# A change to a kernel

A Trainium2 kernel in raw Bass. Each change is traced through the code before it is run; then its result is given, and at the end why.

## The inputs

The reference program's inputs, by name, type and shape:

~~~text
L0_attn_x: float32 [8, 256, 128]
L0_attn_Wq: float32 [128, 128]
L0_attn_bq: float32 [128]
L0_attn_Wk: float32 [128, 128]
L0_attn_bk: float32 [128]
L0_attn_Wv: float32 [128, 128]
L0_attn_bv: float32 [128]
L0_attn_Wo: float32 [128, 128]
L0_attn_bo: float32 [128]
L0_ffn_gate_w: float32 [16, 128]
L0_ffn_w1: float32 [16, 128, 512]
L0_ffn_w2: float32 [16, 512, 128]
L1_attn_Wq: float32 [128, 128]
L1_attn_bq: float32 [128]
L1_attn_Wk: float32 [128, 128]
L1_attn_bk: float32 [128]
L1_attn_Wv: float32 [128, 128]
L1_attn_bv: float32 [128]
L1_attn_Wo: float32 [128, 128]
L1_attn_bo: float32 [128]
L1_ffn_W1: float32 [128, 512]
L1_ffn_b1: float32 [512]
L1_ffn_W2: float32 [512, 128]
L1_ffn_b2: float32 [128]
~~~

## The kernel

This version passes the check below. Parts that the changes do not touch are left out, as marked.

~~~python
from contextlib import ExitStack
import concourse.bass as bass
from concourse import mybir
F32 = mybir.dt.float32
BF16 = mybir.dt.bfloat16
U32 = mybir.dt.uint32
ALU = mybir.AluOpType
ACT = mybir.ActivationFunctionType
AX_X = mybir.AxisListType.X
P = 128
BATCH, SEQ, DM = 8, 256, 128
HEADS = 16
HD = DM // HEADS
HV = HD + 1
TILES = BATCH * SEQ // P
TOKENS = TILES * P
CH = 4
CHUNKS = TILES // CH
CT = CH * P
KT = SEQ // P
GROUPS = 4
JH = HEADS // GROUPS
ITERS = BATCH * GROUPS
VW = JH * HV
TOPU = 27
ROUNDS = 4
MASKED = 1024.0
SCALE = HD ** -0.5
EPS = 1e-5
NEG = -3.0e38
EXPERTS, HID = 16, 512
HC = HID // P
CAP = 160
CAPH = CAP // 2
SLOTS = EXPERTS * CAP
RING = 8
XB = 4
ER = TILES * EXPERTS
PARTS = 3
STACK = PARTS * PARTS * HD
def build(nc, x, w0, bqk0, bv0, bo0, gate, w1, w2, w5, bqk1, bv1, bo1, ffw1, ffb1, ffw2, ffb2,
          ident_d, neg_ident_d, hmask_d, cos_d, sin_d, triu_d, rev_d, spill_d, out):
    with ExitStack() as ctx:
        def sb(name, shape, dt=F32):
            return ctx.enter_context(nc.sbuf_tensor(name, shape, dt))
        def sem(name):
            return ctx.enter_context(nc.semaphore(name))
        def pair(name):
            return [sem(f"{name}0"), sem(f"{name}1")]
        dispatched = nc.dram_tensor("dispatched", (SLOTS + TOKENS, DM), F32, kind="Internal").ap()
        parts_d = nc.dram_tensor("parts_d", (BATCH, 2, PARTS, HD, HEADS * SEQ), BF16, kind="Internal").ap()
        expert_out = nc.dram_tensor("expert_out", (SLOTS, DM), F32, kind="Internal").ap()
# ... lines 53 to 84 left out
        qk_all = sb("qk_all", [P, 2, TOKENS])
        q_st = sb("q_st", [P, JH, SEQ])
        v_all = sb("v_all", [P, TILES, GROUPS, VW])
        v_st = sb("v_st", [P, KT, JH, 32])
        ot_sb = sb("ot_sb", [P, SEQ])
        top = sb("top", [P, 2, 4, 8 * ROUNDS])
        peak = sb("peak", [P, 2, 4])
        rest = sb("rest", [P, 4, SEQ])
        mask = sb("mask", [P, 2, 4, SEQ])
        k_st = sb("k_st", [P, JH, SEQ])
        neg_ident = sb("neg_ident", [P, P])
        row_max = sb("row_max", [P, 4, 2])
        negm = sb("negm", [P, 2, 4])
        s_sb = sb("s_sb", [P, 2, 4, SEQ])
        e_sb = sb("e_sb", [P, 2, 4, SEQ])
        pt_sb = sb("pt_sb", [P, 2, 2, KT, SEQ])
        recip = sb("recip", [P, KT, JH])
        hT = sb("hT", [P, 2, HC, CT])
        parts = [hT[:, s].rearrange("p c n -> p (c n)").bitcast(BF16).rearrange("p (a i n) -> p a i n", i=2, n=CT) for s in range(2)]
        left = s_sb[:, 0].rearrange("p u n -> p (u n)").rearrange("p (i n) -> p i n", i=2)
        q_parts = q_st[:, 0:JH // 2, :].rearrange("p j n -> p (j n)").bitcast(BF16).rearrange("p (j n) -> p j n", j=JH)
        logits = sb("logits", [P, TILES, EXPERTS])
        rt = sb("rt", [P, 4, TILES, EXPERTS])
# ... lines 108 to 115 left out
        ps = ctx.enter_context(nc.psum_tensor("ps", [P, 8, 512], F32))
# ... lines 117 to 132 left out
        k_staged = sem("k_staged")
        top_step = sem("top_step")
        peak_done, tops_done, mask_go = sem("peak_done"), sem("tops_done"), sem("mask_go")
        masked = sem("masked")
        max_done = sem("max_done")
        neg_done = pair("neg_done")
        exp_done = pair("exp_done")
        scores_saved = sem("scores_saved")
        probs_T = pair("probs_T")
        pt_done = pair("pt_done")
        pt_done_v = sem("pt_done_v")
# ... lines 144 to 169 left out
        stored = sem("stored")
        block = ctx.enter_context(nc.Block())
        ps_q, ps_k, ps_v, ps_qr, ps_kr = (ps[:, i, :] for i in range(2, 7))
        ps_down = ps[:, 3, :]
        def ps_T(m):
            return ps[:, m % 2, :]
        def ps_qkv0(c):
            own, other = c % 2, 1 - c % 2
            return [ps[:, i, :] for i in ((2, 3, 4) if c == 0 else (other, own, other))]
        def ps_out(L):
            return ps[:, 2 if L else 1, :]
        ps_logits = ps[:, 0, 0:CH * EXPERTS]
        ps_scores0 = ps[:, 2:4, :].rearrange("p a (b n) -> p (a b) n", b=KT)
        def ps_scores(hp):
            return ps[:, 2 * hp:2 * hp + 2, :].rearrange("p a (b n) -> p (a b) n", b=KT)
        ps_o = ps[:, 6, 0:SEQ]
        ps_ctx = ps[:, 7, 0:SEQ]
        def staggered(a, b):
            order = [(a, 0), (a, 1)] + [e for c in range(2, CHUNKS) for e in ((a, c), (b, c - 2))]
            return order + [(b, CHUNKS - 2), (b, CHUNKS - 1)]
        IN0 = [("qkv0", c) for c in range(CHUNKS)]
        OUT0 = [e for c in range(CHUNKS) for e in (("out0", c), ("gates", c))]
        IN1 = [("qkv1", c) for c in range(CHUNKS)]
        OUT1 = staggered("out1", "mlp")
        AT = {e: m for m, e in enumerate(IN0 + OUT0 + IN1 + OUT1)}
        LEAD = 3
        OUT_LAG = 3
        OUT_AT = [(c + 1) * ITERS // CHUNKS - 1 + OUT_LAG for c in range(CHUNKS - 1)]
        LOOPS = list(zip([LEAD] + [i + 2 for i in OUT_AT], OUT_AT + [ITERS]))
        NORMS = {"qkv0": 0, "gates": 1, "qkv1": 2, "mlp": 3}
        @block.sync
        def _(sp):
            rows = x.rearrange("b (t p) d -> p (b t) d", p=P)
            for c in range(CHUNKS):
                sp.dma_start(x_sb[:, c * CH:(c + 1) * CH, :], rows[:, c * CH:(c + 1) * CH, :]).then_inc(x_in[c], 16)
            for dst, src in ((ident[:], ident_d), (neg_ident[:], neg_ident_d), (hmask[:], hmask_d), (wqkvo[0][:], w0), (bqk[0][:], bqk0),
                             (bv_b[0][:], bv0.partition_broadcast(P)), (bo_b[0][:], bo0.partition_broadcast(P))):
                sp.dma_start(dst, src).then_inc(consts_in, 16)
            for dst, src in ((wqkvo[1][:], w5), (bqk[1][:], bqk1), (bv_b[1][:], bv1.partition_broadcast(P)),
                             (bo_b[1][:], bo1.partition_broadcast(P)), (cos_t[:], cos_d), (sin_t[:], sin_d)):
                sp.dma_start(dst, src).then_inc(late_in, 16)
            for dst, src in ((gate_sb[:], gate), (triu[:], triu_d), (rev[:], rev_d), (spill[:], spill_d)):
                sp.dma_start(dst, src).then_inc(route_in, 16)
            for dst, src in ((ffw1_sb[:], ffw1), (ffw2_sb[:], ffw2.rearrange("(c p) d -> p c d", p=P)),
                             (ffb1_sb[:], ffb1), (ffb2_b[:], ffb2.partition_broadcast(P))):
                sp.dma_start(dst, src).then_inc(ff_in, 16)
            for r in range(RING):
                sp.dma_start(w1_ring[:, r], w1[r]).then_inc(w_in[r], 16)
                sp.dma_start(w2_ring[:, r], w2[r].rearrange("(c p) d -> p c d", p=P)).then_inc(w_in[r], 16)
            sp.wait_ge(setup_dve, 2)
            sp.dma_start(dispatched[0:SLOTS, :].rearrange("(a p) d -> p a d", p=P), zero_rows[:].unsqueeze(1).to_broadcast([P, SLOTS // P, DM])).then_inc(zeroed, 16)
            sp.wait_ge(scattered, 16 * TILES)
            def load_rows(i, s):
                e0 = i * RING + s * XB
                sp.dma_start(xg[:, s], dispatched[bass.ds(e0 * CAP, XB * CAP), :].rearrange("(a p) d -> p a d", p=CAPH))\
                    .then_inc(xg_in[s], 16)
            def store_rows(i, r):
                e = i * RING + r
                sp.wait_ge(y_saved, i * RING + r + 1)
                sp.dma_start(expert_out[bass.ds(e * CAP, CAP), :].rearrange("(a p) d -> p a d", p=CAPH), y_sb[:, r])\
                    .then_inc(y_out, 16)
# ... lines 231 to 239 left out
            for c in range(CHUNKS):
                sp.wait_ge(part_made, PARTS * (c + 1))
                for b in (2 * c, 2 * c + 1):
# ... lines 243 to 247 left out
                    if b >= 2:
                        sp.wait_ge(scores_done[1], 2 * GROUPS * (b - 1))
                    if b:
                        sp.wait_ge(stack_in, 16 * 4 * b)
# ... lines 252 to 262 left out
            sp.wait_ge(stored, 16 * CHUNKS)
        @block.gpsimd
        def _(pool):
            nc.gpsimd.memset(neg_half[:], -0.5).then_inc(setup_done, 1)
            nc.gpsimd.memset(v_st[:], 0.0).then_inc(setup_done, 1)
            nc.gpsimd.memset(v_all[:], 1.0).then_inc(setup_done, 1)
            def rstd(n, c):
                pool.wait_ge(ln_step, (CH + 1) * (n * CHUNKS + c + 1))
                if n == 0 and c == 0:
                    pool.wait_ge(setup_done, 1)
                cs = slice(c * CH, (c + 1) * CH)
                nc.gpsimd.tensor_tensor(ln_rstd[:, cs], ln_ve[:, cs], neg_half[:, cs], ALU.pow).then_inc(rstd_done, 1)
            def add_bias(n, c, bias):
                pool.wait_ge(normed, CH * (n * CHUNKS + c + 1))
                xs = x_sb[:, c * CH:(c + 1) * CH, :]
                nc.gpsimd.tensor_tensor(xs, xs, bias[:].unsqueeze(1).to_broadcast([P, CH, DM]), ALU.add).then_inc(bias_added, 1)
            def spread(dst, i, it, hp):
                b, g = it // GROUPS, it % GROUPS
                src = qk_all[:, i, bass.ds(b * SEQ, SEQ)].unsqueeze(1).to_broadcast([P, 2, SEQ])
                m = hmask[:, bass.ds(g * JH + 2 * hp, 2)].unsqueeze(2).to_broadcast([P, 2, SEQ])
                return nc.gpsimd.tensor_tensor(dst[:, 2 * hp:2 * hp + 2, :], src, m, ALU.mult)
            def stage_q(it, hp):
                if it is not first:
                    pool.wait_ge(scores_done[0], 2 * it + hp - 1)
                spread(q_st, 0, it, hp).then_inc(q_staged[0], 1)
            def stack_row(it):
                return it // GROUPS % 2 * (2 * HEADS) + it % GROUPS * JH
            def stage_stacked(it, hp):
                if hp == 0:
                    pool.wait_ge(stack_in, 16 * 4 * (it // GROUPS + 1))
                if it is not first:
                    pool.wait_ge(scores_done[1], 2 * it + hp - 1)
                nc.gpsimd.tensor_copy(q_parts[:, 2 * hp:2 * hp + 2, :], stack[:, bass.ds(stack_row(it) + 2 * hp, 2), :])\
                    .then_inc(q_staged[1], 1)
            def leave(c, a):
                pool.wait_ge(part_made, PARTS * c + a + 1)
                whole = qk_all[:, :, c * CT:(c + 1) * CT] if a == 0 else left
                nc.gpsimd.tensor_tensor(left, whole, parts[c % 2][:, a], ALU.subtract).then_inc(left_made, 1)
            def stage_k(it, hp):
                if it is not first:
                    pool.wait_ge(probs_T[0], 2 * (2 * it + hp - 1))
                spread(k_st, 1, it, hp).then_inc(k_staged, 1)
            def masks(it, hp):
                n = 2 * it + hp
                pool.wait_ge(peak_done, n + 1)
                if it is not first:
                    pool.wait_ge(probs_T[0], 2 * (n - 1))
                pool.wait_ge(tops_done, 4 * n + 4)
                pool.sem_inc(mask_go, 1)
                for u in range(4):
                    nc.gpsimd.tensor_scalar(mask[:, hp, u, :], s_sb[:, hp, u, :], top[:, hp, u, TOPU - 1:TOPU], peak[:, hp, u:u + 1],
                                            ALU.is_lt, ALU.add).then_inc(masked, 1)
            def stage_v(L, it):
                b, g = it // GROUPS, it % GROUPS
                if it is not first:
                    pool.wait_ge(pv_done[L], 2 * it)
                nc.gpsimd.tensor_copy(
                    v_st[:, :, :, 0:HV],
                    v_all[:, bass.ds(b * KT, KT), bass.ds(g, 1), :].rearrange("p t a (j d) -> p t (a j) d", d=HV),
                ).then_inc(v_staged[L], 1)
            first = 0
            def serve0():
                pool.wait_ge(q_saved[0], 1)
                pool.wait_ge(k_saved[0], 1)
                pool.wait_ge(v_saved[0], CH)
                pool.wait_ge(setup_done, 3)
                def half(it, hp, values, following):
                    if following is not None:
                        stage_q(following, hp)
                    stage_k(it, hp)
                    if values is not None and hp == 0:
                        stage_v(0, values)
                    masks(it, hp)
                def step(it):
                    half(it, 0, it - 1, it + 1)
                    half(it, 1, it - 1, it + 1)
                stage_q(first, 0)
                stage_q(first, 1)
                for it in range(LEAD):
                    for hp in range(2):
                        n = 2 * it + hp
                        half(it, hp, it - 1 if it else None, it + 1)
                        if n + 2 < CHUNKS:
                            rstd(0, n + 2)
                        if n < CHUNKS:
                            add_bias(0, n, bo_b[0])
                pool.wait_ge(q_saved[0], CHUNKS)
                pool.wait_ge(k_saved[0], CHUNKS)
                pool.wait_ge(v_saved[0], TILES)
                for c, (start, end) in enumerate(LOOPS):
                    with pool.Fori(start, min(end, ITERS - 1)) as it:
                        step(it)
                    if c < len(OUT_AT):
                        step(end)
                        rstd(1, c)
                        step(end + 1)
                half(ITERS - 1, 0, ITERS - 2, None)
                half(ITERS - 1, 1, ITERS - 2, None)
                stage_v(0, ITERS - 1)
            def serve1():
                pool.wait_ge(q_saved[1], CHUNKS)
                pool.wait_ge(v_saved[1], TILES)
                def step(it, values):
                    stage_stacked(it, 0)
                    stage_stacked(it, 1)
                    if values is not None:
                        stage_v(1, values)
                step(first, None)
                step(1, first)
                done = 2
                for c in range(1, CHUNKS):
                    for a in range(PARTS):
                        step(done + a, done + a - 1)
                        if a:
                            leave(c, a - 1)
                    end = ITERS if c == CHUNKS - 1 else c * ITERS // CHUNKS
                    with pool.Fori(done + PARTS, end) as it:
                        step(it, it - 1)
                    done = end
                stage_v(1, ITERS - 1)
            rstd(0, 0)
            rstd(0, 1)
            pool.wait_ge(consts_in, 16 * 7)
            serve0()
            rstd(1, CHUNKS - 1)
            pool.wait_ge(zeroed, 16)
            pool.wait_ge(slots_ready, 2)
            for t in range(TILES):
                pool.indirect_dma_start(dispatched[:, :], bass.IndirectOffsetOnAxis(slot_idx[:, t:t + 1], 0),
                                        xn_all[:, t, :], None).then_inc(scattered, 16)
            for r in range(RING):
                pool.wait_ge(ey_done, r + 1)
# ... lines 395 to 398 left out
            for t in range(TILES):
                pool.indirect_dma_start(xn_all[:, t, :], None, expert_out[:, :],
                                        bass.IndirectOffsetOnAxis(back_idx[:, t:t + 1], 0)).then_inc(gathered[t // CH], 16)
            for c in range(CHUNKS):
# ... lines 403 to 417 left out
        def _(act):
            def save_rowsT(use, c):
                m = AT[use, c]
                act.wait_ge(rows_T, m + 1)
                nc.scalar.activation(rowsT[:, m % 2, :], ps_T(m), ACT.Copy).then_inc(rowsT_saved, 1)
            def save_q(c):
                act.wait_ge(proj_done[0], 3 * c + 1)
                nc.scalar.activation(qk_all[:, 0, c * CT:(c + 1) * CT], ps_qkv0(c)[0], ACT.Identity, bias=bqk[0][:, 0:1]).then_inc(q_saved[0], 1)
            def save_rope_q(c):
                if c:
                    act.wait_ge(q_saved[1], c)
                for i, p in enumerate((ps_q, ps_qr)):
                    act.wait_ge(proj_done[1], 5 * c + 1 + i)
                    nc.scalar.activation(rope_t[:, i, 0, :], p, ACT.Identity, bias=bqk[1][:, 2 * i:2 * i + 1]).then_inc(rope_q, 1)
            def part(c, a):
                if a == 0:
                    act.wait_ge(q_saved[1], c + 1)
                    act.wait_ge(k_saved[1], c + 1)
                    if c >= 2:
                        act.wait_ge(parts_out, 16 * 4 * PARTS * (c - 1))
                else:
                    act.wait_ge(left_made, (PARTS - 1) * c + a)
                whole = qk_all[:, :, c * CT:(c + 1) * CT] if a == 0 else left
                nc.scalar.activation(parts[c % 2][:, a], whole, ACT.Copy).then_inc(part_made, 1)
            def save_logits(c):
                act.wait_ge(logits_done, c + 1)
                nc.scalar.activation(logits[:, c * CH:(c + 1) * CH, :], ps_logits.rearrange("p (t e) -> p t e", e=EXPERTS),
                                     ACT.Copy).then_inc(logits_saved, 1)
            def save_hidden(c):
                for i in range(2):
                    act.wait_ge(h_done, HC * c + i + 1)
                    nc.scalar.activation(hT[:, c % 2, i, :], ps[:, 4 + i, :], ACT.Relu, bias=ffb1_sb[:, i:i + 1]).then_inc(h_saved_a, 1)
            after = {"qkv0": save_q, "gates": save_logits, "qkv1": save_rope_q, "mlp": save_hidden}
            def walk(entries):
                save_rowsT(*entries[0])
                for e, following in zip(entries, entries[1:] + [None]):
                    if following:
                        save_rowsT(*following)
                    if e[0] in after:
                        after[e[0]](e[1])
                    if e == ("qkv1", 1):
                        for a in range(PARTS):
                            part(0, a)
            def exps(L, it, hp):
                n = 2 * it + hp
                act.wait_ge(neg_done[L], n + 1)
                if it is not first:
                    act.wait_ge(probs_T[L], 2 * (2 * it + hp - 2) + 2)
                src = ps_scores(hp)
                for u in range(4):
                    nc.scalar.activation(e_sb[:, hp, u, :], src[:, u, :], ACT.Exp,
                                         bias=negm[:, hp, u:u + 1], scale=SCALE).then_inc(exp_done[L], 1)
            def save_scores(it, hp):
                act.wait_ge(scores_done[0], 2 * it + hp + 1)
                if it is not first:
                    act.wait_ge(masked, 4 * (2 * it + hp - 1))
                nc.scalar.activation(s_sb[:, hp], ps_scores0, ACT.Copy).then_inc(scores_saved, 1)
            def top_exps(it, hp):
                n = 2 * it + hp
                for jj in range(2):
                    act.wait_ge(probs_T[0], 2 * n + jj + 1)
                    if it is not first:
                        act.wait_ge(pv_done[0], n - 1)
                    nc.scalar.activation(pt_sb[:, hp, jj].rearrange("p a n -> p (a n)"), ps[:, 4 + jj, :], ACT.Exp, scale=SCALE)\
                        .then_inc(pt_done[0], 1)
            def attention0():
                def first_half(it):
                    save_scores(it, 0)
                    if it is not first:
                        top_exps(it - 1, 0)
                    if it is not first and it is not second:
                        save_ot(0, it - 2)
                def second_half(it):
                    save_scores(it, 1)
                    if it is not first:
                        top_exps(it - 1, 1)
                second = 1
                for n in range(2 * LEAD):
                    (second_half if n % 2 else first_half)(n // 2)
                    if 1 <= n - 1 < CHUNKS:
                        save_rowsT("qkv0", n - 1)
                        save_q(n - 1)
                for c, (start, end) in enumerate(LOOPS):
                    with act.Fori(start, end) as it:
                        first_half(it)
                        second_half(it)
                    if c < len(OUT_AT):
                        first_half(end)
                        second_half(end)
                        save_rowsT("out0", c)
                        first_half(end + 1)
                        second_half(end + 1)
                        save_rowsT("gates", c)
                        save_logits(c)
# ... lines 512 to 515 left out
            def save_pt(it, hp):
                n = 2 * it + hp
                act.wait_ge(probs_T[1], 2 * n + 1)
                if it is not first:
                    act.wait_ge(pv_done[1], n - 1)
                nc.scalar.activation(pt_sb[:, hp, 0].rearrange("p a n -> p (a n)"), ps[:, 4, :], ACT.Copy).then_inc(pt_done[1], 1)
            def save_ot(L, it):
                act.wait_ge(pv_done[L], 2 * it + 2)
                if it is not first:
                    act.wait_ge(ctx_T[L], it)
                nc.scalar.activation(ot_sb[:], ps_o, ACT.Copy).then_inc(ot_saved[L], 1)
            first = 0
            def attention1():
                def step(it, prev, before_prev):
                    if before_prev is not None:
                        save_ot(1, before_prev)
                    exps(1, it, 0)
                    if prev is not None:
                        save_pt(prev, 1)
                    exps(1, it, 1)
                    save_pt(it, 0)
                step(first, None, None)
                step(1, first, None)
                done = 2
                for c in range(1, CHUNKS):
                    for a in range(PARTS):
                        step(done + a, done + a - 1, done + a - 2)
                        part(c, a)
                    end = ITERS if c == CHUNKS - 1 else c * ITERS // CHUNKS
                    with act.Fori(done + PARTS, end) as it:
                        step(it, it - 1, it - 2)
                    done = end
                save_ot(1, ITERS - 2)
                save_pt(ITERS - 1, 1)
# ... lines 550 to 559 left out
            def save_y(e):
                act.wait_ge(ey_done, e + 1)
                if e >= RING:
                    act.wait_ge(y_out, 16 * (e - RING + 1))
                nc.scalar.activation(y_sb[:, e % RING].rearrange("p a d -> p (a d)"),
                                     ps[0:CAPH, 6 + e % 2, 0:2 * DM], ACT.Copy).then_inc(y_saved, 1)
# ... lines 566 to 580 left out
        def _(pe):
            first = 0
            def turn_rows(use, c):
                m = AT[use, c]
                if use in NORMS:
                    pe.wait_ge(normed, CH * (NORMS[use] * CHUNKS + c + 1))
                if m >= 2:
                    pe.wait_ge(rowsT_saved, m - 1)
                for t in range(CH):
                    mm = nc.tensor.transpose(ps_T(m)[:, t * P:(t + 1) * P], xn_all[:, c * CH + t, :], ident[:])
                mm.then_inc(rows_T, 1)
            def qkv(L, c, rT, tile):
                w = wqkvo[L]
                if L and c:
                    pe.wait_ge(q_saved[1], c)
                    pe.wait_ge(k_saved[1], c)
# ... lines 597 to 609 left out
            def project(L, c, tile):
                if L and c:
                    pe.wait_ge(res_done[1], c)
                for t in range(CH):
                    mm = nc.tensor.matmul(ps_out(L)[:, t * P:(t + 1) * P], tile(t), wqkvo[L][:, 3, :], start=True, stop=True)
                mm.then_inc(out_done[L], 1)
            def gates(c, tile):
                for t in range(CH):
                    mm = nc.tensor.matmul(ps_logits[:, t * EXPERTS:(t + 1) * EXPERTS], tile(t), gate_sb[:], start=True, stop=True)
                mm.then_inc(logits_done, 1)
            def beside(use, c):
                if use == "qkv0":
                    pe.wait_ge(k_saved[0], c)
                    pe.wait_ge(v_saved[0], CH * c)
                elif use == "out0":
                    if c:
                        pe.wait_ge(logits_saved, c)
                    pe.wait_ge(ctx_done[0], (c + 1) * ITERS // CHUNKS)
                elif use == "gates":
                    pe.wait_ge(res_done[0], c + 1)
                turn_rows(use, c)
                product(use, c)
            def mlp(c, rT):
                for i in range(HC):
                    if c:
                        pe.wait_ge(h_saved_a if i < 2 else h_saved_v, 2 * c)
                    nc.tensor.matmul(ps[:, 4 + i, :], ffw1_sb[:, i * P:(i + 1) * P], rT, start=True, stop=True).then_inc(h_done, 1)
                if c:
                    mlp_down(c - 1)
                if c == CHUNKS - 1:
                    mlp_down(c)
            def mlp_down(c):
                pe.wait_ge(h_saved_a, 2 * c + 2)
                pe.wait_ge(h_saved_v, 2 * c + 2)
                if c:
                    pe.wait_ge(added, c)
                for t in range(CH):
                    for i in range(HC):
                        mm = nc.tensor.matmul(ps_down[:, t * P:(t + 1) * P], hT[:, c % 2, i, t * P:(t + 1) * P], ffw2_sb[:, i, :],
                                              start=(i == 0), stop=(i == HC - 1))
                mm.then_inc(ff_done, 1)
# ... lines 651 to 654 left out
                def tile(t):
                    return rT[:, t * P:(t + 1) * P]
# ... lines 657 to 664 left out
            def walk(entries):
                turn_rows(*entries[0])
                for e, following in zip(entries, entries[1:] + [None]):
                    if following:
                        turn_rows(*following)
                    product(*e)
            def scores(L, it, hp):
# ... lines 672 to 681 left out
                for jj in range(2):
                    if L == 0:
                        q, k = q_st, qk_all[:, 1, bass.ds(b * SEQ, SEQ)]
                    else:
                        q = q_parts
                        k = stack[:, bass.ds(b % 2 * (2 * HEADS) + HEADS + it % GROUPS * JH + 2 * hp + jj, 1), :].rearrange("p a n -> p (a n)")
                    for qt in range(KT):
                        mm = nc.tensor.matmul(dst[:, 2 * jj + qt, :], q[:, 2 * hp + jj, qt * P:(qt + 1) * P], k, start=True, stop=True)
                mm.then_inc(scores_done[L], 1)
            def masked_scores(it, hp):
                n = 2 * it + hp
                b = it // GROUPS
                pe.wait_ge(k_staged, n + 1)
                for jj in range(2):
                    if not (it is first and hp == 0):
                        pe.wait_ge(pt_done[0], 2 * n + jj - 1)
                    pe.wait_ge(masked, 4 * n + 2 * jj + 2)
                    for kt in range(KT):
                        out = ps[:, 4 + jj, kt * SEQ:(kt + 1) * SEQ]
                        nc.tensor.matmul(out, k_st[:, 2 * hp + jj, kt * P:(kt + 1) * P], qk_all[:, 0, bass.ds(b * SEQ, SEQ)],
                                         start=True, stop=False, skip_group_check=True)
                        for qt in range(KT):
                            mm = nc.tensor.matmul(out[:, qt * P:(qt + 1) * P], mask[:, hp, 2 * jj + qt, kt * P:(kt + 1) * P], neg_ident[:],
                                                  start=False, stop=(qt == KT - 1), skip_group_check=True)
                    mm.then_inc(probs_T[0], 1)
            def turn(L, it, hp):
                n = 2 * it + hp
                for jj in range(2):
                    pe.wait_ge(exp_done[L], 4 * n + 2 * jj + 2)
                    if not (it is first and hp == 0):
                        pe.wait_ge(pt_done_v if jj else pt_done[1], n)
                    for kt in range(KT):
                        for qt in range(KT):
                            mm = nc.tensor.transpose(ps[:, 4 + jj, kt * SEQ + qt * P:kt * SEQ + (qt + 1) * P],
                                                     e_sb[:, hp, 2 * jj + qt, kt * P:(kt + 1) * P], ident[:])
                    mm.then_inc(probs_T[L], 1)
            def sum_values(L, it, hp):
                n = 2 * it + hp
# ... lines 720 to 725 left out
                else:
                    pe.wait_ge(pt_done[1], n + 1)
                    pe.wait_ge(pt_done_v, n + 1)
                for kt in range(KT):
                    for jj in range(2):
                        j = 2 * hp + jj
                        mm = nc.tensor.matmul(ps_o[32 * j:32 * j + 32, :], v_st[:, kt, j, :], pt_sb[:, hp, jj, kt, :],
                                              start=(kt == 0), stop=(kt == KT - 1), skip_group_check=True)
                mm.then_inc(pv_done[L], 1)
            def turn_back(L, it):
                pe.wait_ge(ot_saved[L], it + 1)
                if it is not first:
                    pe.wait_ge(ctx_done[L], it)
                for qt in range(KT):
                    mm = nc.tensor.transpose(ps_ctx[:, qt * P:(qt + 1) * P], ot_sb[:, qt * P:(qt + 1) * P], ident[:])
                mm.then_inc(ctx_T[L], 1)
            def attention0():
                def first_half(it):
                    scores(0, it, 0)
                    masked_scores(it - 1, 0)
                    if it is not second:
                        sum_values(0, it - 2, 1)
                def second_half(it):
                    scores(0, it, 1)
                    masked_scores(it - 1, 1)
                    sum_values(0, it - 1, 0)
                    if it is not second:
                        turn_back(0, it - 2)
# ... lines 754 to 765 left out
                pe.wait_ge(route_in, 16 * 4)
                for c, (start, end) in enumerate(LOOPS):
                    with pe.Fori(start, end) as it:
                        first_half(it)
                        second_half(it)
                    if c < len(OUT_AT):
                        first_half(end)
                        second_half(end)
                        beside("out0", c)
                        first_half(end + 1)
                        second_half(end + 1)
                        beside("gates", c)
                masked_scores(ITERS - 1, 0)
# ... lines 779 to 786 left out
                def first_step(it):
                    scores(1, it, 1)
                    turn(1, it - 1, 1)
                    if it is not second:
                        turn_back(1, it - 2)
                    sum_values(1, it - 1, 0)
                def second_step(it):
                    if it is not last:
                        scores(1, it + 1, 0)
                    if it is not first:
                        sum_values(1, it - 1, 1)
                    turn(1, it, 0)
# ... lines 799 to 830 left out
            def expert_rows(e):
                s = (e // XB) % 2
                pe.wait_ge(xg_in[s], 16 * (e // RING + 1))
                if e >= 2:
                    pe.wait_ge(xeT_done, e - 1)
                for a in range(2):
                    mm = nc.tensor.transpose(ps[:, e % 2, a * CAPH:(a + 1) * CAPH], xg[:, s, 2 * (e % XB) + a, :], ident[0:CAPH, 0:CAPH])
                mm.then_inc(xe_T, 1)
            def expert_up(e):
                r = e % RING
                pe.wait_ge(w_in[r] if e < RING else w_again[r], 32)
                pe.wait_ge(xeT_done, e + 1)
                if e >= 2:
                    pe.wait_ge(relu_done, 2 * (e - 2) + 2)
                for bank in range(2):
                    for i in range(2):
                        c = 2 * bank + i
                        mm = nc.tensor.matmul(ps[:, 2 + 2 * (e % 2) + bank, i * CAP:(i + 1) * CAP],
                                              w1_ring[:, r, c * P:(c + 1) * P], xeT[:, e % 2, :], start=True, stop=True)
                    mm.then_inc(eh_done, 1)
            def expert_down(e):
                pe.wait_ge(relu_done, 2 * e + 2)
                if e >= 2:
                    pe.wait_ge(y_saved, e - 1)
                for a in range(2):
                    for c in range(HC):
                        mm = nc.tensor.matmul(ps[0:CAPH, 6 + e % 2, a * DM:(a + 1) * DM], ehT[:, e % 2, c, a * CAPH:(a + 1) * CAPH],
                                              w2_ring[:, e % RING, c, :], start=(c == 0), stop=(c == HC - 1))
                mm.then_inc(ey_done, 1)
# ... lines 860 to 881 left out
        def _(dve):
            first = 0
            def row_stats(n, c):
                for t in range(c * CH, (c + 1) * CH):
                    last = nc.vector.bn_stats(stats[:, t, :], x_sb[:, t, :])
                last.then_inc(stats_done, 1)
                dve.wait_ge(stats_done, n * CHUNKS + c + 1)
                for t in range(c * CH, (c + 1) * CH):
                    nc.vector.bn_aggr(ln_mv[:, t, :], stats[:, t, :]).then_inc(ln_step, 1)
                dve.wait_ge(ln_step, (CH + 1) * (n * CHUNKS + c) + CH)
                cs = slice(c * CH, (c + 1) * CH)
                nc.vector.tensor_scalar(ln_ve[:, cs], ln_mv[:, cs, 1], EPS, None, ALU.add).then_inc(ln_step, 1)
            def normalize(n, c):
                dve.wait_ge(rstd_done, n * CHUNKS + c + 1)
                for t in range(c * CH, (c + 1) * CH):
                    nc.vector.tensor_scalar(xn_all[:, t, :], x_sb[:, t, :], ln_mv[:, t, 0:1], ln_rstd[:, t:t + 1],
                                            ALU.subtract, ALU.mult).then_inc(normed, 1)
            def save_v(L, c, count):
                dve.wait_ge(proj_done[L], count)
                v = ps_v if L else ps_qkv0(c)[2]
                for t in range(CH):
                    dst = v_all[:, c * CH + t].rearrange("p g (j d) -> p g j d", d=HV)[:, :, :, 0:HD]
                    nc.vector.tensor_tensor(dst, v[:, t * P:(t + 1) * P].rearrange("p (g j d) -> p g j d", g=GROUPS, j=JH),
                                            bv_b[L][:].rearrange("p (g j d) -> p g j d", g=GROUPS, j=JH), ALU.add).then_inc(v_saved[L], 1)
            def save_kv0(c):
                dve.wait_ge(proj_done[0], 3 * c + 2)
                nc.vector.tensor_scalar(qk_all[:, 1, c * CT:(c + 1) * CT], ps_qkv0(c)[1], bqk[0][:, 1:2], None, ALU.add).then_inc(k_saved[0], 1)
                save_v(0, c, 3 * c + 3)
            def save_qkv1(c):
                for i, p in enumerate((ps_k, ps_kr)):
                    dve.wait_ge(proj_done[1], 5 * c + 3 + i)
                    nc.vector.tensor_scalar(rope_t[:, i, 1, :], p, bqk[1][:, 2 * i + 1:2 * i + 2], None, ALU.add).then_inc(rope_step, 1)
                save_v(1, c, 5 * c + 5)
                dve.wait_ge(rope_q, 2 * c + 2)
                dve.wait_ge(rope_step, 6 * c + 2)
                for i, f in enumerate((cos_t, sin_t)):
                    nc.vector.tensor_tensor(rope_t[:, i], rope_t[:, i], f[:].unsqueeze(1).to_broadcast([P, 2, CT]), ALU.mult).then_inc(rope_step, 2)
                dve.wait_ge(rope_step, 6 * c + 6)
                nc.vector.tensor_tensor(qk_all[:, 1, c * CT:(c + 1) * CT], rope_t[:, 0, 1, :], rope_t[:, 1, 1, :], ALU.add).then_inc(k_saved[1], 1)
                nc.vector.tensor_tensor(qk_all[:, 0, c * CT:(c + 1) * CT], rope_t[:, 0, 0, :], rope_t[:, 1, 0, :], ALU.add).then_inc(q_saved[1], 1)
            def top_half(it, hp):
                n = 2 * it + hp
                dve.wait_ge(scores_saved, n + 1)
                if it is not first:
                    dve.wait_ge(masked, 4 * (n - 1))
                dve.sem_inc(top_step, 1)
                k = 1
                for r in range(ROUNDS):
                    src = rest if r else s_sb[:, hp]
                    last = r == ROUNDS - 1
                    for u in range(4):
                        if r:
                            dve.wait_ge(top_step, k - 3 + u * last)
                        nc.vector.max(top[:, hp, u, 8 * r:8 * r + 8], src[:, u, :]).then_inc(tops_done if last else top_step, 1)
                        k += not last
                    if r == 0:
                        dve.wait_ge(top_step, k)
                        nc.vector.tensor_scalar(peak[:, hp], top[:, hp, :, 0], 1 / MASKED, None, ALU.mult).then_inc(peak_done, 1)
                    if not last:
                        for u in range(4):
                            dve.wait_ge(top_step, k - 3)
                            nc.vector.match_replace(rest[:, u, :], top[:, hp, u, 8 * r:8 * r + 8], src[:, u, :], NEG).then_inc(top_step, 1)
                            k += 1
                dve.wait_ge(top_step, k)
                dve.sem_clear(top_step)
            def max_half(it, hp):
                s = ps_scores(hp)
                dve.wait_ge(scores_done[1], 2 * it + hp + 1)
                nc.vector.tensor_reduce(row_max[:, :, hp], s, AX_X, ALU.max).then_inc(max_done, 1)
                dve.wait_ge(max_done, 2 * it + hp + 1)
                nc.vector.tensor_scalar(negm[:, hp, :], row_max[:, :, hp], -SCALE, None, ALU.mult).then_inc(neg_done[1], 1)
            def contexts(L, it):
                b, g = it // GROUPS, it % GROUPS
                dve.wait_ge(ctx_T[L], it + 1)
                v = ps_ctx.rearrange("p (q j d) -> p q j d", q=KT, j=JH)
                nc.vector.reciprocal(recip[:], v[:, :, :, HD]).then_inc(recip_done[L], 1)
                dve.wait_ge(recip_done[L], it + 1)
                dst = xn_all[:, bass.ds(b * KT, KT), bass.ds(g * JH * HD, JH * HD)].rearrange("p q (j d) -> p q j d", d=HD)
                nc.vector.tensor_tensor(dst, v[:, :, :, 0:HD], recip[:].unsqueeze(3).to_broadcast([P, KT, JH, HD]), ALU.mult)\
                    .then_inc(ctx_done[L], 1)
            def attention0():
                for n in range(2 * LEAD):
                    top_half(n // 2, n % 2)
                    if 1 <= n - 1 < CHUNKS:
                        save_kv0(n - 1)
                    if 1 <= n < CHUNKS:
                        normalize(0, n)
                    if n + 2 < CHUNKS:
                        dve.wait_ge(x_in[n + 2], 16)
                        row_stats(0, n + 2)
                def step(it):
                    top_half(it, 0)
                    contexts(0, it - OUT_LAG)
                    top_half(it, 1)
                for c, (start, end) in enumerate(LOOPS):
                    with dve.Fori(start, end) as it:
                        step(it)
                    if c < len(OUT_AT):
                        step(end)
                        add_attention(0, c)
                        top_half(end + 1, 0)
                        contexts(0, end + 1 - OUT_LAG)
                        normalize(1, c)
                        top_half(end + 1, 1)
                for it in range(ITERS - OUT_LAG, ITERS):
                    contexts(0, it)
            def save_pt(it, hp):
                n = 2 * it + hp
                dve.wait_ge(probs_T[1], 2 * n + 2)
                if it is not first:
                    dve.wait_ge(pv_done[1], n - 1)
                nc.vector.tensor_copy(pt_sb[:, hp, 1].rearrange("p a n -> p (a n)"), ps[:, 5, :]).then_inc(pt_done_v, 1)
            def attention1():
                max_half(first, 0)
                max_half(first, 1)
                max_half(1, 0)
                save_pt(first, 0)
                max_half(1, 1)
                save_pt(first, 1)
                with dve.Fori(2, ITERS) as it:
                    max_half(it, 0)
                    save_pt(it - 1, 0)
                    max_half(it, 1)
                    save_pt(it - 1, 1)
                    contexts(1, it - 2)
                save_pt(ITERS - 1, 0)
                save_pt(ITERS - 1, 1)
                contexts(1, ITERS - 2)
                contexts(1, ITERS - 1)
            def add_attention(L, c):
                dve.wait_ge(bias_added, (L * CHUNKS) + c + 1)
                dve.wait_ge(out_done[L], c + 1)
                xs = x_sb[:, c * CH:(c + 1) * CH, :]
                nc.vector.tensor_tensor(xs, xs, ps_out(L).rearrange("p (t d) -> p t d", d=DM), ALU.add).then_inc(res_done[L], 1)
                dve.wait_ge(res_done[L], c + 1)
                row_stats(2 * L + 1, c)
            nc.vector.memset(ones_b[:], 1.0).then_inc(setup_dve, 1)
            nc.vector.memset(zero_rows[:], 0.0).then_inc(setup_dve, 1)
            dve.wait_ge(x_in[0], 16)
            row_stats(0, 0)
            normalize(0, 0)
            dve.wait_ge(consts_in, 16 * 7)
            dve.wait_ge(x_in[1], 16)
            row_stats(0, 1)
            save_kv0(0)
            attention0()
            dve.wait_ge(route_in, 16 * 4)
            nc.vector.tensor_copy(triu_b[:], triu[:]).then_inc(setup_dve, 1)
            add_attention(0, CHUNKS - 1)
            normalize(1, CHUNKS - 1)
            steps = [0]
            def step(ins):
                ins.then_inc(rstep, 1)
                steps[0] += 1
                dve.wait_ge(rstep, steps[0])
            def col(a):
                return a.unsqueeze(2).to_broadcast([P, TILES, EXPERTS])
            lmax, who, esum, prob, place, keep, slot, tmp, weight = (rs[:, i, :] for i in range(9))
            dve.wait_ge(logits_saved, CHUNKS)
            step(nc.vector.tensor_reduce(lmax, logits[:], AX_X, ALU.max))
            step(nc.vector.tensor_tensor(rt[:, 0], logits[:], col(lmax), ALU.subtract))
            step(nc.vector.tensor_scalar(rt[:, 2], rt[:, 0], 0.0, None, ALU.is_ge))
            step(nc.vector.tensor_tensor(rt[:, 2], rt[:, 2], rev[:], ALU.mult))
            step(nc.vector.tensor_reduce(who, rt[:, 2], AX_X, ALU.max))
            step(nc.vector.tensor_tensor(rt[:, 3], rt[:, 2], col(who), ALU.is_equal))
            nc.vector.tensor_copy(mask_b[:], rt[:, 3]).then_inc(mask_done, 1)
            dve.wait_ge(gate_exp, 1)
            step(nc.vector.tensor_reduce(esum, rt[:, 1], AX_X, ALU.add))
            step(nc.vector.reciprocal(prob, esum))
            dve.wait_ge(cum_done, 1)
            step(nc.vector.tensor_tensor(rt[:, 0], rt[:, 3], ps[:, 6, 0:ER].rearrange("p (t e) -> p t e", e=EXPERTS), ALU.mult))
            step(nc.vector.tensor_reduce(place, rt[:, 0], AX_X, ALU.add))
            step(nc.vector.tensor_scalar(keep, place, float(CAP), None, ALU.is_le))
            step(nc.vector.tensor_scalar(tmp, who, -float(CAP), float(EXPERTS * CAP - 1), ALU.mult, ALU.add))
            step(nc.vector.tensor_tensor(slot, tmp, place, ALU.add))
            step(nc.vector.tensor_tensor(tmp, slot, spill[:], ALU.subtract))
            step(nc.vector.tensor_tensor(tmp, tmp, keep, ALU.mult))
            nc.vector.tensor_tensor(slot_idx[:], tmp, spill[:], ALU.add).then_inc(slots_ready, 1)
            nc.vector.tensor_tensor(back_idx[:], slot, keep, ALU.mult).then_inc(slots_ready, 1)
            step(nc.vector.tensor_tensor(weight, prob, keep, ALU.mult))
            for e in range(EXPERTS):
                for bank in range(2):
# ... lines 1064 to 1066 left out
                    nc.vector.tensor_scalar(ehT[:, e % 2, 2 * bank:2 * bank + 2, :].rearrange("p c n -> p (c n)"),
                                            ps[:, 2 + 2 * (e % 2) + bank, 0:2 * CAP], 0.0, None, ALU.max).then_inc(relu_done, 1)
            dve.wait_ge(ey_done, EXPERTS)
            nc.vector.memset(ring[STACK // 32 * 32:P], 0.0).then_inc(stack_zeroed, 1)
            def add_moe(c):
                dve.wait_ge(gathered[c], 16 * CH)
                for t in range(c * CH, (c + 1) * CH):
                    nc.vector.scalar_tensor_tensor(out=x_sb[:, t, :], in0=xn_all[:, t, :], scalar=weight[:, t:t + 1], in1=x_sb[:, t, :],
                                                   op0=ALU.mult, op1=ALU.add).then_inc(moe_added, 1)
                dve.wait_ge(moe_added, CH * (c + 1))
                row_stats(2, c)
# ... lines 1078 to 1088 left out
            def save_hidden(c):
                for i in range(2, HC):
                    dve.wait_ge(h_done, HC * c + i + 1)
                    nc.vector.tensor_scalar(hT[:, c % 2, i, :], ps[:, 4 + i, :], ffb1_sb[:, i:i + 1], 0.0, ALU.add, ALU.max).then_inc(h_saved_v, 1)
            def add_mlp(c):
                dve.wait_ge(bias_added, 2 * CHUNKS + c + 1)
                dve.wait_ge(ff_done, c + 1)
                xs = x_sb[:, c * CH:(c + 1) * CH, :]
                nc.vector.tensor_tensor(xs, xs, ps_down.rearrange("p (t d) -> p t d", d=DM), ALU.add).then_inc(added, 1)
            for c in range(CHUNKS + 3):
                if c < CHUNKS:
# ... lines 1100 to 1106 left out
def kernel(**inputs):
# ... lines 1108 to 1113 left out
    def columns(*rows):
        return np.ascontiguousarray(np.stack(rows, axis=1))
    d = np.arange(DM) % HD
    inv_freq = (f32(1.0) / f32(10000.0) ** (np.arange(0, HD, 2, dtype=f32) / f32(HD))).astype(f32)
    angle = (inv_freq[d % (HD // 2)][:, None] * np.tile(np.arange(SEQ, dtype=f32), CT // SEQ)[None, :]).astype(f32)
    sign = np.where(d % 2 == 0, f32(-1), f32(1))[:, None]
    token = np.arange(TILES, dtype=f32)[None, :] * P + np.arange(P, dtype=f32)[:, None]
    arrays = {
        "x": a["L0_attn_x"],
# ... lines 1123 to 1137 left out
        "ident_d": np.eye(P, dtype=f32),
        "neg_ident_d": np.eye(P, dtype=f32) * f32(-MASKED),
        "hmask_d": (np.arange(DM)[:, None] // HD == np.arange(HEADS)[None, :]).astype(f32),
        "cos_d": np.cos(angle).astype(f32),
        "sin_d": (sign * np.sin(angle)).astype(f32),
# ... lines 1143 to 1148 left out
    args = {k: nc.dram_tensor(f"in_{k}", v.shape, F32, kind="ExternalInput").ap() for k, v in arrays.items()}
    out = nc.dram_tensor("out_0", (BATCH, SEQ, DM), F32, kind="ExternalOutput").ap()
# ... lines 1151 to 1154 left out
~~~

## The check

Each version is built for the chip and then run in the instruction-level simulator with its race detector on. The run must end, and the outputs must be finite and agree with the reference within bounds. A version can fail by a data race, a semaphore race, a deadlock, NaN or inf, wrong values, a read of memory that it has not written, or a refusal by the build. The simulator fills memory that was never written with NaN and refuses most reads of bytes that still belong to an earlier tile. The race detector takes semaphore waits and drains, with what follows from them, as order. Queue order serves between TensorE's matmuls and transposes, except in the row-tile case below; on another engine it does not order a compute instruction's write after an earlier compute instruction's read, whatever the distance. It also counts as data races, when nothing orders them, two engines on one PSUM bank and 32-partition quadrant, reads included; two matmuls from different row tiles of one tiling mode into one bank and quadrant; and two Pool instructions in which different Q7 cores both read or both write the same 16 partitions, the cores being counted from each operand's start partition. A wait on an engine's compute instruction covers its earlier compute instructions. Most reads of SBUF or PSUM bytes last written under another tensor's name are refused, padding included.

## Change 1, to the kernel above

~~~diff
--- before.py
+++ after.py
@@ -197,6 +197,9 @@
         OUT_AT = [(c + 1) * ITERS // CHUNKS - 1 + OUT_LAG for c in range(CHUNKS - 1)]
         LOOPS = list(zip([LEAD] + [i + 2 for i in OUT_AT], OUT_AT + [ITERS]))
         NORMS = {"qkv0": 0, "gates": 1, "qkv1": 2, "mlp": 3}
+        def mask_unit(engine, hp, u):
+            engine.tensor_scalar(mask[:, hp, u, :], s_sb[:, hp, u, :], top[:, hp, u, TOPU - 1:TOPU], peak[:, hp, u:u + 1],
+                                 ALU.is_lt, ALU.add).then_inc(masked, 1)
         @block.sync
         def _(sp):
             rows = x.rearrange("b (t p) d -> p (b t) d", p=P)
@@ -310,8 +313,7 @@
                 pool.wait_ge(tops_done, 4 * n + 4)
                 pool.sem_inc(mask_go, 1)
                 for u in range(4):
-                    nc.gpsimd.tensor_scalar(mask[:, hp, u, :], s_sb[:, hp, u, :], top[:, hp, u, TOPU - 1:TOPU], peak[:, hp, u:u + 1],
-                                            ALU.is_lt, ALU.add).then_inc(masked, 1)
+                    mask_unit(nc.gpsimd, hp, u)
             def stage_v(L, it):
                 b, g = it // GROUPS, it % GROUPS
                 if it is not first:
@@ -357,7 +359,7 @@
                         rstd(1, c)
                         step(end + 1)
                 half(ITERS - 1, 0, ITERS - 2, None)
-                half(ITERS - 1, 1, ITERS - 2, None)
+                stage_k(ITERS - 1, 1)
                 stage_v(0, ITERS - 1)
             def serve1():
                 pool.wait_ge(q_saved[1], CHUNKS)
@@ -919,7 +921,7 @@
                 dve.wait_ge(rope_step, 6 * c + 6)
                 nc.vector.tensor_tensor(qk_all[:, 1, c * CT:(c + 1) * CT], rope_t[:, 0, 1, :], rope_t[:, 1, 1, :], ALU.add).then_inc(k_saved[1], 1)
                 nc.vector.tensor_tensor(qk_all[:, 0, c * CT:(c + 1) * CT], rope_t[:, 0, 0, :], rope_t[:, 1, 0, :], ALU.add).then_inc(q_saved[1], 1)
-            def top_half(it, hp):
+            def top_half(it, hp, done=None):
                 n = 2 * it + hp
                 dve.wait_ge(scores_saved, n + 1)
                 if it is not first:
@@ -934,11 +936,13 @@
                             dve.wait_ge(top_step, k - 3 + u * last)
                         nc.vector.max(top[:, hp, u, 8 * r:8 * r + 8], src[:, u, :]).then_inc(tops_done if last else top_step, 1)
                         k += not last
-                    if r == 0:
-                        dve.wait_ge(top_step, k)
-                        nc.vector.tensor_scalar(peak[:, hp], top[:, hp, :, 0], 1 / MASKED, None, ALU.mult).then_inc(peak_done, 1)
+                    if r == 1 and done is not None:
+                        contexts(0, done)
                     if not last:
                         for u in range(4):
+                            if r == 0 and u == 2:
+                                dve.wait_ge(top_step, k - 2)
+                                nc.vector.tensor_scalar(peak[:, hp], top[:, hp, :, 0], 1 / MASKED, None, ALU.mult).then_inc(peak_done, 1)
                             dve.wait_ge(top_step, k - 3)
                             nc.vector.match_replace(rest[:, u, :], top[:, hp, u, 8 * r:8 * r + 8], src[:, u, :], NEG).then_inc(top_step, 1)
                             k += 1
@@ -950,11 +954,13 @@
                 nc.vector.tensor_reduce(row_max[:, :, hp], s, AX_X, ALU.max).then_inc(max_done, 1)
                 dve.wait_ge(max_done, 2 * it + hp + 1)
                 nc.vector.tensor_scalar(negm[:, hp, :], row_max[:, :, hp], -SCALE, None, ALU.mult).then_inc(neg_done[1], 1)
-            def contexts(L, it):
-                b, g = it // GROUPS, it % GROUPS
+            def reciprocals(L, it):
                 dve.wait_ge(ctx_T[L], it + 1)
                 v = ps_ctx.rearrange("p (q j d) -> p q j d", q=KT, j=JH)
                 nc.vector.reciprocal(recip[:], v[:, :, :, HD]).then_inc(recip_done[L], 1)
+            def contexts(L, it):
+                b, g = it // GROUPS, it % GROUPS
+                v = ps_ctx.rearrange("p (q j d) -> p q j d", q=KT, j=JH)
                 dve.wait_ge(recip_done[L], it + 1)
                 dst = xn_all[:, bass.ds(b * KT, KT), bass.ds(g * JH * HD, JH * HD)].rearrange("p q (j d) -> p q j d", d=HD)
                 nc.vector.tensor_tensor(dst, v[:, :, :, 0:HD], recip[:].unsqueeze(3).to_broadcast([P, KT, JH, HD]), ALU.mult)\
@@ -971,8 +977,8 @@
                         row_stats(0, n + 2)
                 def step(it):
                     top_half(it, 0)
-                    contexts(0, it - OUT_LAG)
-                    top_half(it, 1)
+                    reciprocals(0, it - OUT_LAG)
+                    top_half(it, 1, it - OUT_LAG)
                 for c, (start, end) in enumerate(LOOPS):
                     with dve.Fori(start, end) as it:
                         step(it)
@@ -980,10 +986,16 @@
                         step(end)
                         add_attention(0, c)
                         top_half(end + 1, 0)
-                        contexts(0, end + 1 - OUT_LAG)
+                        reciprocals(0, end + 1 - OUT_LAG)
                         normalize(1, c)
-                        top_half(end + 1, 1)
+                        top_half(end + 1, 1, end + 1 - OUT_LAG)
+                dve.wait_ge(tops_done, 4 * 2 * ITERS)
+                dve.wait_ge(masked, 4 * (2 * ITERS - 1))
+                dve.wait_ge(probs_T[0], 2 * (2 * ITERS - 2))
+                for u in range(4):
+                    mask_unit(nc.vector, 1, u)
                 for it in range(ITERS - OUT_LAG, ITERS):
+                    reciprocals(0, it)
                     contexts(0, it)
             def save_pt(it, hp):
                 n = 2 * it + hp
@@ -1003,11 +1015,13 @@
                     save_pt(it - 1, 0)
                     max_half(it, 1)
                     save_pt(it - 1, 1)
+                    reciprocals(1, it - 2)
                     contexts(1, it - 2)
                 save_pt(ITERS - 1, 0)
                 save_pt(ITERS - 1, 1)
-                contexts(1, ITERS - 2)
-                contexts(1, ITERS - 1)
+                for it in (ITERS - 2, ITERS - 1):
+                    reciprocals(1, it)
+                    contexts(1, it)
             def add_attention(L, c):
                 dve.wait_ge(bias_added, (L * CHUNKS) + c + 1)
                 dve.wait_ge(out_done[L], c + 1)
~~~

### Trace

1. Hunks in order.
   - `mask_unit(engine, hp, u)`: one helper writing `mask[:, hp, u]` from `s_sb`, `top`, `peak`, incrementing `masked`.
   - `masks` on Pool calls it with `nc.gpsimd`.
   - Pool's last `half(ITERS - 1, 1, ITERS - 2, None)` becomes `stage_k(ITERS - 1, 1)`, so Pool makes no masks for n = 63.
   - `top_half` gains `done`; `peak` moves between the second and third round-0 `match_replace`; `contexts(0, done)` may run after the round-1 maxes.
   - `contexts` is split into `reciprocals` (`ctx_T`, bank 7, `recip`, `recip_done`) and `contexts` (`recip_done`, bank 7, `xn_all`, `ctx_done`).
   - DVE `step` and the end+1 step use the split; the tail gains three waits and four DVE masks.
   - `attention1` calls the two parts back to back.

2. Helper. It is defined in the body of `build`, after `mask`, `s_sb`, `top`, `peak` and `masked`. For Pool the operands, operations and increment are the old ones. This alters nothing there.

3. Pool's removed half. With ITERS = 32, the old call did: no `stage_q` (following None), `stage_k(31, 1)`, no `stage_v` (hp is 1), then `masks(31, 1)`. Only the masks are lost, with waits on `peak_done` 64, `probs_T[0]` 124, `tops_done` 256 and a `mask_go` increment. No printed line waits on `mask_go`. `k_staged` still reaches 64.

4. Do the new DVE masks carry the lost waits? The tail waits `tops_done` 4·2·32 = 256, `masked` 4·63 = 252 and `probs_T[0]` 2·62 = 124.
   - `top[:, 1, u, 26]` is written by the round-3 max, which makes `tops_done`; 256 is the last of them.
   - `peak[:, 1]` is an earlier DVE instruction, covered by the same wait.
   - `s_sb[:, 1]` is ACT's write, covered by `scores_saved` 64 in `top_half(31, 1)`.
   - `mask[:, 1]` was last read by PE for n = 61, whose last increment brings `probs_T[0]` to 124; it was last written by Pool for n = 61, covered by `masked` 252.

   All four are ordered.

5. `masked` now has two incrementing engines: can a wait be met by the wrong one? Pool gives 4·63 = 252 in total. PE waits 4n + 2jj + 2: for n = 62, 250 and 252; for n = 63, 254 and 256. DVE increments only after `dve.wait_ge(masked, 4 * (2 * ITERS - 1))`, that is after all of Pool's. So 254 can be reached only with Pool complete and DVE's second unit done. The largest ACT wait is 4·62 = 248. That line closes the semaphore question.

6. Legality on DVE: `tensor_scalar` with one SBUF tensor and two fp32 [P, 1] pointer scalars. The Trainium skill's VectorE page requires two such scalars to share a dtype; both are fp32. Every operand starts at partition 0, so its different-quadrant hazard is absent. `is_lt` then `add` gives 0 or 1 plus `peak`, the same fp32 form as on Pool.

7. Does a later writer of these buffers lose its order now that DVE reads them? The printed alias is `left = s_sb[:, 0]`, while DVE's masks read index 1. Nothing printed rewrites `mask`, `top`, `peak` or `s_sb[:, 1]` afterwards. Aliases in the left-out declaration lines cannot be judged here.

8. `top_half` counting. `top_step` is 1 after `sem_inc`; four maxes take it to 5 and k to 5. The `match_replace` at u=0 waits 2 (k=5), at u=1 waits 3 (k=6). At u=2, k=7: the new wait is k − 2 = 5, then 4 for the replace. Could the two replaces fill the 5 while max u=3 is unfinished? They are later on the same engine, and a wait on an engine's compute instruction covers its earlier compute instructions; counts 2 to 5 belong to the four maxes. `peak` therefore reads finished columns `top[:, hp, :, 0]`. Round 1 writes columns 8 to 15 and does not touch them. `peak` does not increment `top_step`, before or after, so k still goes 9, 13, 17, 21, 25 and 29 (round 3 adds none), and the final wait and clear hold.

9. Is the old `peak` still being read when rewritten? For n, `dve.wait_ge(masked, 4 * (n - 1))` covers every mask through n − 2, the previous user of that hp. That closes it.

10. `recip` is one buffer, and DVE queue order does not order a write after an earlier read. `reciprocals(it)` waits `ctx_T` it + 1; PE's `turn_back(it)` waits `ctx_done` it, made by `contexts(it − 1)`, the previous reader. The read in `contexts` follows `recip_done` it + 1. The chain survives the split. The same PE wait keeps bank 7 free of PE writes until `contexts` has read it, even though that now comes later.

11. Does delaying `contexts` deadlock? At it = 3, DVE runs `top_half(3, 0)`, `reciprocals(0)`, then `top_half(3, 1)`, which first waits `scores_saved` 8. PE's `second_half(3)` issues `scores(3, 1)` first; only at its end does `turn_back(1)` wait `ctx_done` 1 from `contexts(0)`. ACT's `save_scores(3, 1)` follows `top_exps(2, 0)` (`pv_done` 3, from `sum_values(1, 0)` in `second_half(2)`) and `save_ot(1)` (`ctx_T` 1, from `turn_back(0)`); neither needs `contexts(0)`. Pool's masks for n = 5 need `probs_T[0]` 8, earlier on PE. A middle trip has the same offsets.

12. Chunk boundary, c = 0: end = 10. PE's `beside("out0", 0)` waits `ctx_done` 8, given by `contexts(7)` within `top_half(10, 1)`; PE has already issued those scores. Then DVE does `add_attention`, `top_half(11, 0)`, `reciprocals(8)`, `normalize(1, 0)`, `top_half(11, 1, 8)`. Pool's `rstd(1, 0)` comes after its step 10 and needs only `add_attention`'s statistics. PE's `turn_back(9)` waits `ctx_done` 9, after `scores(11, 1)`. `normalize` writes tiles 0 to 3; `contexts(8)` is batch 2, tiles 4 and 5. Swapping their order overlaps nothing.

13. End: the loop's last `contexts` is 28; the tail does 29, 30, 31. The added waits need Pool's n = 62 masks (`probs_T` 122, `tops_done` 252) and PE's n = 61 product, which in `second_half(31)` precedes `turn_back(29)`; that needs `ctx_done` 29, already given. PE's tail is partly left out, but later turn-backs are not needed by the DVE masks. Pool's `stage_k(31, 1)` needs 124 too. No cycle appears.

14. `attention1`: reciprocals followed at once by contexts, for it − 2 and then 30 and 31, gives the former instruction order. Nothing changes.

15. Weighing: no fault was found. The riskiest new access is DVE's write to `mask[:, 1]` with its shared increment of `masked`; the waits for 252 and `probs_T[0]` 124 close it. What remains is unseen aliases and PE's tail. The forecast is a pass.

Verdict before the run: it passes the check (chance of passing: 90 in 100).

### Result

The version passed the check.

## Why change 1 passed

A near version failed with a data race:

~~~text
RaceCondition: Single-core race (core 0)
WRITE(mask) without proper synchronization with prior op READ(mask) which is PE instruction #1376, but this WRITE is only synchronized with PE instructions through #1374.
Prior Instruction I-3682 :  PE Matmult out=[dt.float32@ps_set+2048:[[4096, 128], [1, 128]]] in=[dt.float32@neg_ident_set:[[128, 128], [1, 128]], dt.float32@mask_set+1024:[[2048, 128], [1, 128]]] start_tensor_calc=False stop_tensor_calc=False tile_size=(128, 128) tile_position=(0, 0) 
[cut]
~~~

From that version to this one:

~~~diff
--- before.py
+++ after.py
@@ -992,4 +992,5 @@
                 dve.wait_ge(tops_done, 4 * 2 * ITERS)
                 dve.wait_ge(masked, 4 * (2 * ITERS - 1))
+                dve.wait_ge(probs_T[0], 2 * (2 * ITERS - 2))
                 for u in range(4):
                     mask_unit(nc.vector, 1, u)
~~~

The easiest place to break is the DVE write of `mask[:, 1]` for n = 63, taken over when `half(ITERS - 1, 1, ITERS - 2, None)` became `stage_k(ITERS - 1, 1)`. That buffer half was last read by PE in `masked_scores(30, 1)`, n = 61, whose increments bring `probs_T[0]` to 124. `dve.wait_ge(probs_T[0], 2 * (2 * ITERS - 2))` waits for exactly 124. In the kernel before the change, Pool's `masks` held the same bound, `2 * (n - 1)`.

The near version lacks only that wait. Its `masked` wait of 252 reaches Pool's n = 62 masks, which had waited for 122, so PE was covered only through n = 60. `scores_saved` 64 adds `scores(0, 31, 1)`, which `second_half` issues before the n = 61 product.

The message names a PE matmul reading `mask_set+1024`, hp = 1 and u = 0, into `ps_set+2048`, bank 4: jj = 0. It is PE #1376, with order known only through #1374. That fits n = 61's first mask read, likely one matmul after the `k_st` one. The writer's line is cut; the added wait makes DVE likely. The deciding rule, a write must be ordered after an earlier read of the same bytes by another engine, by waits and drains with what follows from them, comes from the check and the message.

DVE waits for 252 before adding to `masked`, so 254 and 256 cannot be met early.

On a chip. No chip run of this version is shown, and a pass in the simulator leaves that open.

The trace in hindsight. The forecast was right. Step 4 decided it: it named PE's read for n = 61 and the wait of 124, the very pair that the near version leaves open. Step 5 closed the shared `masked` count.

Step 8 is false in "21, 25 and 29 (round 3 adds none)": k goes 1, 5, 9, 13, 17, 21, 25 and ends at 25, since three rounds add eight each. `top_step` also ends at 25, so its conclusion stands.

Step 7 left aliases in left-out lines open and step 13 left part of PE's tail open; the pass shows no reported race or deadlock there in the simulator.

To carry over, when the last trip of a buffer's writer moves to another engine: carry over each wait of the old writer that the new engine's other waits do not already cover, and check that the wait on the buffer's last reader covers that reader's final trip, not one trip earlier.
